# A change to a kernel

A Trainium2 kernel in raw Bass. Each change is traced through the code before it is run; then its result is given, and at the end why.

## The inputs

From the reference program:

~~~python
kernel_name = 'mk_adaln_d2_jaxref_r8_ba14d4'
~~~

The reference program's inputs, by name, type and shape:

~~~text
L0_attn_x: float32 [32, 256, 128]
L0_attn_Wq: float32 [128, 128]
L0_attn_Wk: float32 [128, 128]
L0_attn_Wv: float32 [128, 128]
L0_attn_Wo: float32 [128, 128]
L0_attn_ln_g: float32 [128]
L0_attn_ln_b: float32 [128]
L0_attn_head_scales: float32 [8]
L0_attn_head_dirs: float32 [8, 3]
L0_ffn_gate_w: bfloat16 [32, 128]
L0_ffn_bias: float32 [32]
L0_ffn_W1: bfloat16 [32, 128, 64]
L0_ffn_W3: bfloat16 [32, 128, 64]
L0_ffn_W2: bfloat16 [32, 64, 128]
L0_ffn_sw1: bfloat16 [64, 128]
L0_ffn_sw3: bfloat16 [64, 128]
L0_ffn_sw2: bfloat16 [128, 64]
L0_c: float32 [32, 128]
L0_wmod: float32 [128, 768]
L1_attn_Wk: float32 [128, 128]
L1_attn_bk: float32 [128]
L1_attn_Wq: float32 [128, 128]
L1_attn_bq: float32 [128]
L1_attn_Wv: float32 [128, 128]
L1_attn_bv: float32 [128]
L1_attn_Wbeta: float32 [16, 128]
L1_attn_bbeta: float32 [16]
L1_attn_conv_k: float32 [128, 4]
L1_attn_conv_q: float32 [128, 4]
L1_attn_conv_v: float32 [128, 4]
L1_attn_rms_w: float32 [8]
L1_attn_Wout: float32 [128, 128]
L1_attn_bout: float32 [128]
L1_ffn_norm_scale: float32 [128]
L1_ffn_w_router: float32 [8, 128]
L1_ffn_w_up: float32 [8, 704, 128]
L1_ffn_w_down: float32 [8, 128, 352]
L1_c: float32 [32, 128]
L1_wmod: float32 [128, 768]
~~~

## The kernel

This version passes the check below. Parts that the changes do not touch are left out, as marked.

~~~python
from contextlib import ExitStack
import numpy as np
import concourse.bass as bass
from concourse import mybir
F32 = mybir.dt.float32
BF16 = mybir.dt.bfloat16
U32 = mybir.dt.uint32
ALU = mybir.AluOpType
ACT = mybir.ActivationFunctionType
AX = mybir.AxisListType
B, T, D = 32, 256, 128
N = B * T
LN_EPS = 1e-5
RMS_EPS = 1e-6
CH = 512
NCH = N // CH
BPC = CH // T
H0, DH0 = 8, 16
GROUPS, PER = 2, 4
SLOT = 32
KB = T // SLOT
NEG = -1e30
SCALE0 = 1.0 / DH0 ** 0.5
GEO_D = 3
# ... lines 25 to 30 left out
def constants():
    p = np.arange(128)
    quad, slot = p // SLOT, p % SLOT
# ... lines 34 to 36 left out
    f["mean"] = np.full((128, 128), 1.0 / 128)
    half = DH0 // 2
    inv = (1.0 / np.float32(10000.0) ** (np.arange(0, DH0, 2, dtype=np.float32) / np.float32(DH0))).astype(np.float32)
    freqs = np.outer(np.arange(T, dtype=np.float32), inv).astype(np.float32).astype(np.float64)
    cos, sin = np.zeros((128, T)), np.zeros((128, T))
    for i in range(128):
        cos[i] = np.cos(freqs[:, i % half])
        sin[i] = np.sin(freqs[:, i % half]) * (-1 if i % DH0 < half else 1)
# ... lines 45 to 52 stand in the diff
    f["by_head"] = (p % H1)[:, None] == np.arange(H1)[None, :]
    m = np.arange(SLOT)
    for half in range(2):
        f[f"head_sum{half}"] = (h[:, None] == (m % H1)[None, :]) & (m // H1 == half)[None, :]
    f["less_own"] = -1.0 * (p[:, None] % DH1 == np.arange(DH1)[None, :])
    t = np.arange(1, T + 1, dtype=np.float64)
    f["step"] = np.broadcast_to(t, (128, T))
    at = 128 * np.arange(T // 128)[None, :] + p[:, None] + 1.0
# ... lines 61 to 64 left out
    f["row_no"] = p[:, None]
    f["tile_no"] = np.broadcast_to(np.arange(N // 128, dtype=np.float64), (128, N // 128))
    f["past"] = N + p[:, None]
    tile, choice = np.meshgrid(np.arange(N // 128), np.arange(K1), indexing="ij")
    f["choice_row"] = 128.0 * (tile + choice * (N // 128) + 1.0).reshape(1, -1) + p[:, None]
    f = {k: np.ascontiguousarray(v, dtype=np.float32) for k, v in f.items()}
    b = {}
    b["spread_bf"] = (p % (2 * SLOT) < SLOT)[:, None] & (slot[:, None] == slot[None, :])
# ... lines 73 to 78 stand in the diff
    at, out = 0, {}
    for k, v in tables.items():
        out[k] = (at, at + v.shape[1])
        at += v.shape[1]
    return out, at
class Named(dict):
    def __getattr__(self, name):
# ... lines 86 to 88 left out
class Scope(ExitStack):
# ... lines 90 to 92 left out
    def sb(self, name, shape, dt=F32):
        return self.enter_context(self.nc.sbuf_tensor(f"{self.name}_{name}", shape, dt))
    def ps(self, name, shape=(128, 512), dt=F32):
        return self.enter_context(self.nc.psum_tensor(f"{self.name}_{name}", list(shape), dt))
    def sems(self, names, tag=""):
        made = {n: self.nc.alloc_semaphore(f"{self.name}_{n}{tag}") for n in names.split()}
        self.taken += made.values()
        return Named(made)
# ... lines 101 to 112 left out
def refine_roots(nc, dve, y, t, v, made, at):
    if at:
        dve.wait_ge(made, at)
    nc.vector.scalar_tensor_tensor(t, y, Rstd.CUBE, y, ALU.mult, ALU.mult).then_inc(made, 1)
    dve.wait_ge(made, at + 1)
    nc.vector.tensor_tensor(t, t, v, ALU.mult).then_inc(made, 1)
    dve.wait_ge(made, at + 2)
    nc.vector.scalar_tensor_tensor(t, t, -1.25 / Rstd.CUBE, t, ALU.add, ALU.mult).then_inc(made, 1)
    dve.wait_ge(made, at + 3)
    nc.vector.scalar_tensor_tensor(y, t, 1.875, y, ALU.add, ALU.mult).then_inc(made, 1)
    dve.wait_ge(made, at + 4)
    nc.vector.scalar_tensor_tensor(t, y, -0.5, y, ALU.mult, ALU.mult).then_inc(made, 1)
# ... lines 125 to 129 left out
def load_phase(nc, dram, g):
# ... lines 131 to 133 left out
    with Scope(nc, "load") as s:
        rows = s.sb("rows", [128, 4, PAR, TILES, D])
        unit = s.sb("unit", [128, PAR, TILES, D])
# ... lines 137 to 162 left out
        both = range(PAR)
# ... lines 164 to 245 left out
        def _(act):
            def modulate(i):
                for par in both:
# ... lines 249 to 252 left out
                    for j in range(BPC):
                        b = batch(i, par, j)
                        last = nc.scalar.activation(h[:, i % 3, par, j * T:(j + 1) * T], channel[par][:, j * T:(j + 1) * T],
                                                    ACT.Identity, scale=g.mod[:, 0, 1, bass.ds(b, 1)],
                                                    bias=g.mod[:, 0, 0, bass.ds(b, 1)])
                    last.then_inc(k[par].modulated, 1)
            def norm2(i):
                run = i + 1
                act.wait_ge(c.shift, run + 1)
                for par in both:
# ... lines 263 to 265 left out
                    for r in range(TILES):
                        j = SIDE + par * TILES + r
                        last = nc.scalar.activation(unit2[:, par, r, :], token[par][:, 128 * r:128 * r + 128], ACT.Identity,
                                                    scale=y[:, run % 2, j:j + 1], bias=shift[:, run % 2, j:j + 1])
                    last.then_inc(k[par].unit2, 1)
            def affine(i):
                for par in both:
                    act.wait_ge(k[par].by_channel2, i + 1)
                    nc.scalar.activation(g.xnT[:, cols(i, par)], channel2[par][:, :], ACT.Identity,
                                         scale=ln[:, 0:1], bias=ln[:, 1:2]).then_inc(k[par].xn, 1)
# ... lines 276 to 369 left out
        def _(pool):
            def norm(i, run, first):
                pool.wait_ge(c.shift, run + 1)
                for par in both:
# ... lines 374 to 376 left out
                    for r in range(TILES):
                        j = first + par * TILES + r
                        last = nc.gpsimd.tensor_scalar(unit[:, par, r, :], rows[:, i % 4, par, r, :], y[:, run % 2, j:j + 1],
                                                       shift[:, run % 2, j:j + 1], ALU.mult, ALU.add)
                    last.then_inc(k[par].unit, 1)
            norm(0, 0, 0)
            norm(1, 0, SIDE)
            for i in range(0, LAST - 1):
                norm(i + 2, i + 1, 0)
UNITS = (((6, 0, 256), (7, 256, 256)), ((4, 0, 192), (5, 192, 192), (0, 384, 64), (1, 448, 64)), ((2, 0, 128), (3, 128, 128)))
# ... lines 387 to 401 stand in the diff
        tk = s.sb("tk", [128, 2, T])
        q = s.sb("q", [128, 2, T])
        kk = s.sb("k", [128, 2, T])
# ... lines 405 to 420 stand in the diff
        aoT = s.sb("aoT", [128, KB, PAIRS, DH0])
        ao = s.sb("ao", [128, T])
        gated = s.sb("gated", [128, T])
# ... lines 424 to 440 stand in the diff
            sp.dma_start(dirs[:, :, :], dram["dirs"]).then_inc(k.w_in, 16)
            sp.dma_start(wo[:, :], dram["wo"]).then_inc(k.w_in, 16)
            sp.dma_start(hs[:, :], dram["hs"]).then_inc(k.w_in, 16)
        @block.tensor
        def _(pe):
            pe.wait_ge(k.w_in, 64)
# ... lines 447 to 453 stand in the diff
                if b > 2:
                    pe.wait_ge(k.gated, b - 2)
                project(k_wide_ps[:, 0:T], 2, b)
                project(k_wide_ps[:, T:2 * T], 3, b).then_inc(k.k_made, 1)
            def front_geo(b, par):
                if b == 0:
                    pe.wait_ge(k.signed, 2)
                pe.wait_ge(k.tq, b + 1)
                pe.wait_ge(k.q_ready, b + 1)
                nc.tensor.matmul(q_rows_ps[:, 0:T], dirs[:, 0, :], q[:, par, :], start=True, stop=True)
# ... lines 464 to 481 stand in the diff
                        rows = slice(HALF * gr, HALF * gr + HALF)
                        two = S[:, gr, c - size:c + size].rearrange("p (n j) -> p n j", n=2)
                        nc.tensor.matmul(two[:, :, size - 2 * SLOT:size], g.t("spread_bf")[rows, :],
                                         g.t("mask_pair")[rows, :].rearrange("p (n j) -> p n j", n=2),
                                         start=n == odd[0][0], stop=False, skip_group_check=True, tile_position=(HALF * gr, 0))
                for n, c, size in UNITS[u]:
                    for gr in both:
                        rows = slice(HALF * gr, HALF * gr + HALF)
                        seen = SLOT * (n + 1) if n in TRIMMED else size
# ... lines 491 to 504 stand in the diff
                pe.wait_ge(k.v_diag, GROUPS * (b + 1))
                pe.wait_ge(k.out_turned, b)
# ... lines 507 to 520 stand in the diff
            scores(0, 0, 0)
            scores(0, 0, 1)
            for b in range(B):
                par = b % 2
                more = b + 1 < B
# ... lines 526 to 599 stand in the diff
            def front_qk(b):
                dve.wait_ge(k.q_ready, b)
                dve.wait_ge(k.q_made, b + 1)
                nc.vector.tensor_tensor(tq[:, :, :].rearrange("p s t -> p (s t)"), q_rows_ps[:, :], g.t("rope"), ALU.mult)\
                    .then_inc(k.tq, 1)
                dve.wait_ge(k.k_ready, b)
                dve.wait_ge(k.k_made, b + 1)
                nc.vector.tensor_tensor(tk[:, :, :].rearrange("p s t -> p (s t)"), k_wide_ps[:, :], g.t("rope"), ALU.mult)\
                    .then_inc(k.tk, 1)
            def front_v(b):
# ... lines 610 to 651 stand in the diff
                nc.vector.transpose(oT[:, :].rearrange("p o n i -> p (o n i)"), O[:, :, :].rearrange("p o t -> p (o t)"))\
                    .then_inc(k.out_turned, 1)
            def reciprocals(b):
                dve.wait_ge(k.out_turned, b + 1)
                nc.vector.reciprocal(coef[:, :, :].rearrange("p o n -> p (o n)"), oT[:, :, :, DH0].rearrange("p o n -> p (o n)"))\
                    .then_inc(k.recip, 1)
            def turn_mixed(b):
                dve.wait_ge(k.combined, b + 1)
                dve.wait_ge(k.out_made, b)
                nc.vector.transpose(ao[:, :], aoT[:, :, :, :].rearrange("p n o d -> p (n o d)")).then_inc(k.mixed_turned, 1)
            nc.vector.memset(v_diag[:, :, :, :, :], 0.0).then_inc(k.cleared, 1)
# ... lines 663 to 714 stand in the diff
        @block.gpsimd
        def _(pool):
            def diagonal(out, rows, mask, heads, size):
                return nc.gpsimd.tensor_tensor(out, rows[:, :, None, :].to_broadcast([128, KB, heads, size]),
                                               mask[:, None, :, None].to_broadcast([128, KB, heads, size]), ALU.mult)
            def combine(b):
                pool.wait_ge(k.recip, b + 1)
                nc.gpsimd.tensor_tensor(coef[:, :, :], coef[:, :, :],
                                        share[:, :, :].rearrange("p o s -> p (o s)")[:, :, None].to_broadcast([128, 2 * PAIRS, KB]),
                                        ALU.mult).then_inc(k.coef, 1)
                pool.wait_ge(k.coef, b + 1)
                pool.wait_ge(k.combined, b)
                nc.gpsimd.tensor_tensor(scaled[:, :, :, :].rearrange("p o n d -> p (o n) d"),
                                        oT[:, :, :, 0:DH0].rearrange("p o n d -> p (o n) d"),
                                        coef[:, :, :].rearrange("p o n -> p (o n)")[:, :, None].to_broadcast([128, 2 * PAIRS * KB, DH0]),
                                        ALU.mult).then_inc(k.scaled, 1)
                pool.wait_ge(k.scaled, b + 1)
                if b > 0:
                    pool.wait_ge(k.mixed_turned, b)
                kinds = scaled[:, :, :, :].rearrange("p (o s) n d -> p o s n d", s=2)
                nc.gpsimd.tensor_tensor(aoT[:, :, :, :].rearrange("p n o d -> p o n d"), kinds[:, :, 0], kinds[:, :, 1], ALU.add)\
                    .then_inc(k.combined, 1)
            def add_turned(b, par):
                pool.wait_ge(k.tq, b + 1)
                if b > 1:
                    pool.wait_ge(k.rows_made, b - 1)
                    pool.wait_ge(k.q_diag, b - 1)
                nc.gpsimd.tensor_tensor(q[:, par], tq[:, 0], tq[:, 1], ALU.add).then_inc(k.q_ready, 1)
# ... lines 743 to 751 stand in the diff
                pool.wait_ge(k.geo_weighed, b)
                for gr in both:
                    diagonal(v_diag[:, gr, :, :, 0:DH0], v_rows[:, :, gr, :], g.t("own_in_pair"), 2, DH0).then_inc(k.v_diag, 1)
            def spread_queries(b, par):
# ... lines 756 to 810 stand in the diff
class Chain:
    def __init__(self, eng, sem, per, it):
        self.eng, self.sem, self.per, self.it, self.n = eng, sem, per, it, 0
    def __call__(self, ins, wait=True):
        ins.then_inc(self.sem, 1)
        self.n += 1
        assert self.n <= self.per
# ... lines 818 to 822 left out
ROW = D + E0
def route_phase(nc, dram, g):
    SIDE = PAR * TILES
    CHOICES = SIDE * K0
# ... lines 827 to 830 left out
    with Scope(nc, "route") as s:
        gate_w = s.sb("gate_w", [128, E0], BF16)
        gate_wf = s.sb("gate_wf", [128, E0])
        bias = s.sb("bias", [128, E0])
        iota = s.sb("iota", [128, CAP], BF16)
        before = s.sb("before", [128, 128], BF16)
        ones = s.sb("ones", [128, 128], BF16)
# ... lines 838 to 840 left out
        unit = s.sb("unit", [128, PAR * CH])
# ... lines 842 to 846 left out
        rows = s.sb("rows", [128, 2, SIDE, ROW])
        score = s.sb("score", [128, 2, SIDE, E0])
# ... lines 849 to 860 left out
        own = s.sb("own", [128, SIDE, K0, E0])
        slot = s.sb("slot", [128, CHOICES])
        off = s.sb("off", [128, CHOICES, CAP], BF16)
        by_slot = s.sb("by_slot", [128, CHOICES, CAP], BF16)
# ... lines 865 to 877 left out
        pair = lambda i: bass.ds(i * (PAR * CH), PAR * CH)
# ... lines 879 to 965 left out
        def _(act):
# ... lines 967 to 970 left out
            def modulate(i):
                act.wait_ge(c.unit, i + 1)
                for j in range(PAR * BPC):
                    b = i * (PAR * BPC) + j
                    last = nc.scalar.activation(g.xnT[:, bass.ds(b * T, T)], unit[:, j * T:(j + 1) * T], ACT.Identity,
                                                scale=g.mod[:, 0, 4, bass.ds(b, 1)], bias=g.mod[:, 0, 3, bass.ds(b, 1)])
# ... lines 977 to 988 left out
            def weigh(i):
                at = i % 2
# ... lines 991 to 1038 left out
            nc.vector.tensor_copy(before[:, :], g.t("before")).then_inc(c.consts, 1)
            nc.vector.tensor_copy(ones[:, :], g.t("ones")).then_inc(c.consts, 1)
# ... lines 1041 to 1137 left out
def experts_phase(nc, dram, g):
    LAST = E0 // PAR - 1
    AHEAD = 8
    with Scope(nc, "exp") as s:
# ... lines 1142 to 1145 left out
        rows = s.sb("rows", [128, E0 * ROW])
# ... lines 1147 to 1152 left out
        turned = s.ps("turned")
# ... lines 1154 to 1180 left out
        def _(pe):
            def turn(i):
# ... lines 1183 to 1188 left out
            def make_up(i):
# ... lines 1190 to 1192 left out
                for half in range(2):
                    for par in range(PAR):
                        at = (half * PAR + par) * 128
# ... lines 1196 to 1285 left out
def project_phase(nc, dram, g):
# ... lines 1287 to 1291 left out
    with Scope(nc, "proj") as s:
# ... lines 1293 to 1295 left out
        bias = s.sb("bias", [128, 4])
# ... lines 1297 to 1315 left out
        front = [s.ps(f"front{par}") for par in range(PAR)]
        made = [s.ps(f"made{n}") for n in range(4)]
# ... lines 1318 to 1327 left out
        both = range(PAR)
# ... lines 1329 to 1333 left out
        def unit(i, par):
            return g.vT[:, cols(i, par)].rearrange("p (r c) -> p r c", c=D)
# ... lines 1336 to 1728 left out
def delta_phase(nc, dram, g):
    COLS = B * DH1
    HALF = B // 2
# ... lines 1732 to 1734 left out
    QUAD = 4
# ... lines 1736 to 1738 left out
    AHEAD = 3
# ... lines 1740 to 1744 left out
        A = s.sb("A", [128, 8, COLS])
# ... lines 1746 to 2020 left out
def mix_phase(nc, dram, g):
# ... lines 2022 to 2032 left out
    with Scope(nc, "mix") as s:
# ... lines 2034 to 2047 left out
        unit = s.sb("unit", [128, PAR, TILES, D])
        h4 = s.sb("h4", [128, PAR, CH])
        rows = s.sb("rows", [128, 2, PAR, TILES, K1, ROW1])
        ids = s.sb("ids", [128, N // 128, K1], U32)
        slot = s.sb("slot", [128, N // 128 * K1], U32)
# ... lines 2053 to 2062 left out
        before = s.sb("before", [128, 128], BF16)
        ones = s.sb("ones", [128, 128], BF16)
        score = s.sb("score", [128, SIDE, E1])
# ... lines 2066 to 2076 left out
        own = s.sb("own", [128, SIDE, K1, E1])
# ... lines 2078 to 2080 left out
        front = [s.ps(f"front{par}") for par in range(PAR)]
# ... lines 2082 to 2094 left out
        both = range(PAR)
# ... lines 2096 to 2322 left out
            nc.vector.tensor_copy(before[:, :], g.t("before")).then_inc(c.consts, 1)
            nc.vector.tensor_copy(ones[:, :], g.t("ones")).then_inc(c.consts, 1)
# ... lines 2325 to 2460 left out
                table(nc.vector.tensor_tensor_scan(ends[:, :], g.t("ones")[:, 0:E1], used[:, :], 0.0, ALU.mult, ALU.add), wait=False)
# ... lines 2462 to 2501 left out
        def _(pool):
# ... lines 2503 to 2515 left out
            def send(i):
# ... lines 2517 to 2528 left out
                for par in both:
                    pool.wait_ge(k[par].rows_read, i + 1)
                    for j in range(TILES):
                        for n in range(K1):
                            at = (first + par * TILES + j) * K1 + n
# ... lines 2534 to 2542 left out
def ffn_phase(nc, dram, g):
    P = len(HC)
    RING = 16
    AHEAD = 2
    BEHIND = 2
    WIDE = P * 128
    with Scope(nc, "ffn") as s:
# ... lines 2550 to 2561 left out
        def _(sp):
            for n in range(TILES1):
                row = nc.sync.value_load(g.tile_row[0:1, n:n + 1], min_val=0, max_val=E1 * CAP1 + (E1 - 1) * 128)
# ... lines 2565 to 2576 left out
        def _(pe):
            def turn(n):
# ... lines 2579 to 2677 left out
def combine_phase(nc, dram, g, out):
    DEEP = 4
    with Scope(nc, "comb") as s:
        rows = s.sb("rows", [128, DEEP, K1, TILES, D])
# ... lines 2682 to 2701 left out
        def _(pe):
            def turn(c):
# ... lines 2704 to 2734 left out
        def _(dve):
            def add(c):
                dve.wait_ge(rows_in[c % DEEP], 32 * (c // DEEP + 1))
                if c > 1:
                    dve.wait_ge(k.turned, c - 1)
                nc.vector.tensor_tensor(mixed[:, c % 2], rows[:, c % DEEP, 0], rows[:, c % DEEP, 1], ALU.add).then_inc(k.mixed, 1)
            def gate(c):
                dve.wait_ge(k.turned, c + 1)
# ... lines 2743 to 2757 left out
def launch_arrays(inputs):
# ... lines 2759 to 2767 left out
    out["ln"] = np.stack([a["L0_attn_ln_g"], a["L0_attn_ln_b"]], 1)
    def packed(w):
        return w.reshape((GROUPS, PER, DH0) + w.shape[1:]).swapaxes(0, 1).reshape(w.shape)
    half = DH0 // 2
    turn = np.concatenate([np.arange(half, DH0), np.arange(half)])
    turned = lambda w: w.reshape(H0, DH0, D)[:, turn].reshape(D, D)
    wq, wk, wv = (a[f"L0_attn_W{n}"] for n in "qkv")
# ... lines 2775 to 2791 stand in the diff
    out["sw13"] = np.stack([a["L0_ffn_sw1"].T, a["L0_ffn_sw3"].T], 1)
    out["sw2"] = a["L0_ffn_sw2"].T
    out["w13"] = np.concatenate([a["L0_ffn_W1"], a["L0_ffn_W3"]], 2).transpose(1, 0, 2)
    out["w2"] = a["L0_ffn_W2"].transpose(1, 0, 2)
    out["w1_qkv"] = np.stack([a[f"L1_attn_W{n}"].T for n in "kqv"], 1)
    out["w_beta"] = a["L1_attn_Wbeta"].T
    out["b1"] = np.stack([a[f"L1_attn_b{n}"] for n in "kqv"] + [np.repeat(a["L1_attn_bbeta"], DH1)], 1)
    out["taps"] = np.stack([a[f"L1_attn_conv_{n}"] for n in "kqv"], 1)
    out["v_taps"] = a["L1_attn_conv_v"].T.reshape(1, -1)
    at = np.arange(D)
# ... lines 2802 to 2810 left out
def build(nc, dram, out):
# ... lines 2812 to 2814 left out
    with ExitStack() as ctx:
# ... lines 2816 to 2818 left out
        def t(name):
            if name in cols:
                return g.tab[:, cols[name][0]:cols[name][1]]
            return g.tab_bf[:, cols_bf[name][0]:cols_bf[name][1]]
        g.t = t
        g.mod = ctx.enter_context(nc.sbuf_tensor("mod", [128, 2, 6, B], F32))
# ... lines 2825 to 2827 left out
        g.rows = nc.dram_tensor("rows", (N + CAP, ROW), F32, kind="Internal").ap()
# ... lines 2829 to 2842 left out
        g.bT = rates.enter_context(nc.sbuf_tensor("bT", [128, N], F32))
# ... lines 2844 to 2849 left out
        g.tile_row = ctx.enter_context(nc.sbuf_tensor("tile_row", [128, TILES1], mybir.dt.int32))
# ... lines 2851 to 2866 left out
~~~

## The check

Each version is built for the chip and then run in the instruction-level simulator with its race detector on. The run must end, and the outputs must be finite and agree with the reference within bounds. A version can fail by a data race, a semaphore race, a deadlock, NaN or inf, wrong values, a read of memory that it has not written, or a refusal by the build. The simulator fills memory that was never written with NaN and refuses most reads of bytes that still belong to an earlier tile.

## Change 1, to the kernel above

~~~diff
--- before.py
+++ after.py
@@ -45,8 +45,14 @@
     f["rope"] = np.concatenate([cos, sin], axis=1)
     f["own_in_pair"] = (quad % 2)[:, None] == np.arange(2)[None, :]
     f["own_scaled"] = SCALE0 * ((p // DH0 % PER)[:, None] == np.arange(PER)[None, :])
-    f["scan_start"] = np.where(slot < GROUPS, 1.0, -3e38)[:, None]
-    f["mask_own"] = np.where(slot[:, None] < np.arange(SLOT)[None, :], NEG, 0.0)
+    row = p % (2 * SLOT)
+    rate, bound = row < PER, (row >= PER) & (row < 3 * PER)
+    f["scan_start"] = np.where(rate, 1.0, -3e38)[:, None]
+    f["scan_cap"] = np.broadcast_to(np.where(rate, 1.0, 3e38)[:, None], (128, T))
+    f["row_cap"] = np.where(rate, 3e38, 0.0)[:, None]
+    f["rate_row"], f["bound_row"] = rate[:, None], bound[:, None]
+    head = np.where(rate, row, np.where(bound, (row - PER) // 2, -1))
+    f["own_row"] = head[:, None] == np.arange(PER)[None, :]
     h = p // DH1
     f["same_head"] = h[:, None] == h[None, :]
     f["to_head"] = h[:, None] == (p % H1)[None, :]
@@ -73,6 +79,7 @@
     late = slot[:, None] < np.arange(2 * SLOT)[None, :]
     own, none = np.where(late, NEG, 0.0), np.zeros((128, SLOT))
     b["mask_pair"] = np.concatenate([own, none, own[:, 0:SLOT]], axis=1)
+    b["mask_turned"] = np.tile(np.where(slot[:, None] > np.arange(SLOT)[None, :], NEG, 0.0), (1, 2))
     b = {k: np.ascontiguousarray(v, dtype=np.float32) for k, v in b.items()}
     return f, b
 def table_columns(tables):
@@ -387,15 +394,18 @@
 TURNS = ((6, 0), (4, 1), (0, 1), (2, 2))
 TURNED_BEFORE = (1, 3, 4)
 TRIMMED = (4, 6)
-NU = len(UNITS)
+WIDE = tuple(T - SLOT * n for n in range(KB))
+GEO_A, GEO_B, GEO_C = ((0, 0), (1, 256), (7, 480)), ((2, 0), (3, 192), (4, 352)), ((5, 256), (6, 352))
+GEO_AT = {**{n: c for n, c in GEO_A}, **{n: 512 + c for n, c in GEO_B}, **{n: 992 + c - 256 for n, c in GEO_C}}
+A, B_, C = 3, 4, 5
+NU = 5
 PAIRS, HALF = PER // 2, 2 * SLOT
-BOUND = GROUPS
 PAIR_OFF = [SLOT * (2 * (n // 2) * (n // 2 + 1) + n % 2 * (2 * (n // 2) + 2)) for n in range(KB + 1)]
 def attention_phase(nc, dram, g):
     with Scope(nc, "attn") as s:
         w = s.sb("w", [128, 5, 128])
         wo = s.sb("wo", [128, 128])
-        dirs = s.sb("dirs", [128, 2 + GROUPS, 128])
+        dirs = s.sb("dirs", [128, 2, 128])
         hs = s.sb("hs", [128, PAIRS])
         share = s.sb("share", [128, PAIRS, 2])
         tq = s.sb("tq", [128, 2, T])
@@ -405,16 +415,14 @@
         q_diag = s.sb("q_diag", [128, 2, KB, PER, SLOT])
         v_rows = s.sb("v_rows", [128, KB, GROUPS, DH0])
         v_diag = s.sb("v_diag", [128, GROUPS, KB, 2, SLOT])
-        geo_rows = s.sb("geo_rows", [128, 2, T])
+        key_rows = s.sb("key_rows", [128, T])
+        key_diag = s.sb("key_diag", [128, 2, KB, PER, SLOT])
         run_max = s.sb("run_max", [128, T])
-        geo_cols = s.sb("geo_cols", [128, 2, KB, SLOT])
-        kp_wide = s.sb("kp_wide", [128, 2, GROUPS, KB, SLOT])
-        geo_own = s.sb("geo_own", [128, 2, GROUPS, KB, SLOT])
+        query_rows = s.sb("query_rows", [128, 2, T])
         mx = s.sb("mx", [128, GROUPS, KB])
         p_att = s.sb("p_att", [128, GROUPS, PAIR_OFF[KB]])
-        PITCH = T + SLOT
-        p_geo = s.sb("p_geo", [128, GROUPS, KB * PITCH])
-        turned = s.sb("turned", [128, 2, GROUPS, KB * T])
+        p_geo = s.sb("p_geo", [128, GROUPS, sum(WIDE)])
+        turned = s.sb("turned", [128, GROUPS, KB * T])
         oT = s.sb("oT", [128, PAIRS, 2 * KB, SLOT])
         coef = s.sb("coef", [128, PAIRS * 2, KB])
         scaled = s.sb("scaled", [128, PAIRS * 2, KB, DH0])
@@ -424,17 +432,20 @@
         score = [s.ps(f"score{i}", (128, GROUPS, 2 * T)) for i in range(2)]
         q_rows_ps, k_wide_ps = (s.ps(name) for name in ("q_rows", "k_wide"))
         O = s.ps("out", (128, PAIRS, 2 * T))
-        k = s.sems("w_in cleared signed ones share_ready q_made k_made v_made rows_made kp_made tq tk q_ready k_ready q_diag v_turned"
-                   " v_diag rows_copied kp_copied ran_max bounds_made cols_turned geo_cols geo_own own_exp geo_exp"
-                   " att_turned geo_turned att_weighed geo_weighed recip coef scaled combined out_turned mixed_turned out_made gated"
+        k = s.sems("w_in cleared signed ones share_ready q_made k_made v_made rows_made tq tk q_ready k_ready q_diag v_turned"
+                   " v_diag keys_copied key_diag ran_max moving"
+                   " att_turned att_weighed geo_weighed recip coef scaled combined out_turned mixed_turned out_made gated"
                    " x_done")
-        by_slot = [s.sems("scored max_read att_exp", n) for n in range(2)]
+        by_unit = [s.sems("made max_read exped", n) for n in range(NU + 1)]
         block = s.block()
         tokens = lambda b: bass.ds(b * T, T)
         both = range(GROUPS)
-        def unit(b, u):
-            at = NU * b + u
-            return score[at % 2], by_slot[at % 2], at // 2
+        def buffer(b, u):
+            return score[(NU * b + min(u, NU * (u != C) + 2 * (u == C))) % 2]
+        def wait_buffer(engine, b, u):
+            earlier, of = divmod(NU * b + u - 2, NU)
+            if earlier >= 0:
+                engine.wait_ge(by_unit[C if of == 2 else of].exped, earlier + 1)
         @block.sync
         def _(sp):
             sp.dma_start(w[:, :, :], dram["w_attn"]).then_inc(k.w_in, 16)
@@ -447,7 +458,8 @@
             def project(out, n, b):
                 return nc.tensor.matmul(out, w[:, n, :], g.xnT[:, tokens(b)], start=True, stop=True)
             def front_qk(b):
-                pe.wait_ge(k.rows_copied, b)
+                pe.wait_ge(k.keys_copied, b)
+                pe.wait_ge(k.moving, b)
                 project(q_rows_ps[:, 0:T], 0, b)
                 project(q_rows_ps[:, T:2 * T], 1, b).then_inc(k.q_made, 1)
                 pe.wait_ge(k.v_turned, b)
@@ -464,18 +476,14 @@
                 pe.wait_ge(k.tk, b + 1)
                 pe.wait_ge(k.k_ready, b + 1)
                 nc.tensor.matmul(q_rows_ps[:, T:2 * T], dirs[:, 1, :], kk[:, par, :], start=True, stop=True).then_inc(k.rows_made, 1)
-                for gr in both:
-                    last = nc.tensor.matmul(k_wide_ps[:, gr * T:(gr + 1) * T], dirs[:, 2 + gr, :], kk[:, par, :],
-                                            start=True, stop=True)
-                last.then_inc(k.kp_made, 1)
             def front_v(b):
-                pe.wait_ge(k.kp_copied, b + 1)
+                pe.wait_ge(k.tk, b + 1)
                 project(k_wide_ps[:, 0:T], 4, b).then_inc(k.v_made, 1)
             def scores(b, par, u):
-                S, by, turn = unit(b, u)
+                S = buffer(b, u)
                 pe.wait_ge(k.q_diag, b + 1)
                 pe.wait_ge(k.k_ready, b + 1)
-                pe.wait_ge(by.att_exp, turn)
+                wait_buffer(pe, b, u)
                 odd = UNITS[u][1::2]
                 for n, c, size in odd:
                     for gr in both:
@@ -491,14 +499,40 @@
                         last = nc.tensor.matmul(S[:, gr, c:c + seen], q_diag[rows, par, n], kk[rows, par, 0:seen],
                                                 start=False, stop=n == UNITS[u][-1][0], skip_group_check=True,
                                                 tile_position=(HALF * gr, 0))
-                last.then_inc(by.scored, 1)
+                last.then_inc(by_unit[u].made, 1)
+            def geo(b, par, u, parts):
+                S = buffer(b, u)
+                pe.wait_ge(k.moving, b + 1)
+                pe.wait_ge(k.key_diag, b + 1)
+                if u != C:
+                    wait_buffer(pe, b, u)
+                starts = [c for _, c in parts]
+                for group in (starts[0:2], starts[2:]):
+                    for gr in both:
+                        rows = slice(HALF * gr, HALF * gr + HALF)
+                        apart = group[1] - group[0] if len(group) == 2 else SLOT
+                        if group:
+                            own = S[:, gr, group[0]:group[0] + len(group) * apart].rearrange("p (n j) -> p n j", n=len(group))
+                            nc.tensor.matmul(own[:, :, 0:SLOT], g.t("spread_bf")[rows, :],
+                                             g.t("mask_turned")[rows, 0:len(group) * SLOT].rearrange("p (n j) -> p n j", j=SLOT),
+                                             start=u != C and group[0] == starts[0], stop=False, skip_group_check=True,
+                                             tile_position=(HALF * gr, 0))
+                for n, c in parts:
+                    for gr in both:
+                        rows = slice(HALF * gr, HALF * gr + HALF)
+                        last = nc.tensor.matmul(S[:, gr, c:c + WIDE[n]], key_diag[rows, par, n], query_rows[rows, par, SLOT * n:T],
+                                                start=False, stop=n == parts[-1][0], skip_group_check=True,
+                                                tile_position=(HALF * gr, 0))
+                last.then_inc(by_unit[u].made, 1)
             def weigh(kind):
                 for n in range(KB):
                     for pair in range(PAIRS):
                         rows = slice(HALF * pair, HALF * pair + HALF)
                         for gr in both:
+                            weights = p_geo[rows, gr, GEO_AT[n]:GEO_AT[n] + WIDE[n]] if kind else \
+                                turned[rows, gr, n * T + SLOT * n:(n + 1) * T]
                             last = nc.tensor.matmul(O[HALF * gr:HALF * gr + HALF, pair, kind * T + SLOT * n:kind * T + T],
-                                                    v_diag[rows, gr, n], turned[rows, kind, gr, n * T + SLOT * n:(n + 1) * T],
+                                                    v_diag[rows, gr, n], weights,
                                                     start=n == 0, stop=n == KB - 1, tile_position=(HALF * pair, HALF * gr))
                 return last
             def weigh_att(b):
@@ -507,14 +541,14 @@
                 pe.wait_ge(k.att_turned, len(TURNS) * (b + 1))
                 weigh(0).then_inc(k.att_weighed, 1)
             def weigh_geo(b):
-                pe.wait_ge(k.geo_turned, b + 1)
+                pe.wait_ge(by_unit[B_].exped, b + 1)
                 weigh(1).then_inc(k.geo_weighed, 1)
             def mix(b):
                 pe.wait_ge(k.v_turned, min(b + 2, B))
                 pe.wait_ge(k.mixed_turned, b + 1)
                 nc.tensor.matmul(k_wide_ps[:, T:2 * T], wo[:, :], ao[:, :], start=True, stop=True).then_inc(k.out_made, 1)
             front_qk(0)
-            pe.wait_ge(k.cleared, 4)
+            pe.wait_ge(k.cleared, 3)
             pe.wait_ge(k.ones, PER)
             front_geo(0, 0)
             front_v(0)
@@ -526,74 +560,65 @@
                 if more:
                     front_qk(b + 1)
                 scores(b, par, 2)
-                if b > 0:
-                    weigh_geo(b - 1)
+                geo(b, par, C, GEO_C)
+                geo(b, par, A, GEO_A)
                 if more:
                     front_geo(b + 1, 1 - par)
+                    front_v(b + 1)
+                geo(b, par, B_, GEO_B)
+                if more:
                     scores(b + 1, 1 - par, 0)
-                    front_v(b + 1)
                     scores(b + 1, 1 - par, 1)
                 weigh_att(b)
                 if b > 0:
                     mix(b - 1)
-            weigh_geo(B - 1)
+                weigh_geo(b)
             mix(B - 1)
         @block.scalar
         def _(act):
-            act.wait_ge(k.cleared, 4)
-            def own_exps(b, par):
-                act.wait_ge(k.geo_own, 3 * (b + 1))
-                act.wait_ge(k.geo_turned, b)
-                nc.scalar.activation(p_geo[:, :, :].rearrange("p g (n i) -> p g n i", i=PITCH)[:, :, :, 0:SLOT], geo_own[:, par], ACT.Exp)\
-                    .then_inc(k.own_exp, 1)
-            def geo_exps(b, par, pair):
-                act.wait_ge(k.geo_cols, b + 1)
-                act.wait_ge(k.kp_copied, b + 1)
-                for n in (2 * pair, 2 * pair + 1):
-                    if n > 0:
-                        for gr in both:
-                            last = nc.scalar.activation(p_geo[:, gr, n * T:n * T + SLOT * n],
-                                                        kp_wide[:, par, gr, 0:n, :].rearrange("p n i -> p (n i)"), ACT.Exp,
-                                                        scale=geo_cols[:, par, n, gr:gr + 1],
-                                                        bias=geo_cols[:, par, n, BOUND + 2 * gr:BOUND + 2 * gr + 1])
-                last.then_inc(k.geo_exp, 1)
+            act.wait_ge(k.cleared, 3)
+            def geo_exps(b, u, parts):
+                S = buffer(b, u)
+                act.wait_ge(by_unit[u].made, b + 1)
+                act.wait_ge(k.geo_weighed, b)
+                c = parts[0][1]
+                at, size = GEO_AT[parts[0][0]], sum(WIDE[n] for n, _ in parts)
+                nc.scalar.activation(p_geo[:, :, at:at + size], S[:, :, c:c + size], ACT.Exp).then_inc(by_unit[u].exped, 1)
             def att_exps(b, u):
-                S, by, turn = unit(b, u)
+                S = buffer(b, u)
                 if b > 0:
                     act.wait_ge(k.att_turned, len(TURNS) * (b - 1) + TURNED_BEFORE[u])
-                act.wait_ge(by.max_read, turn + 1)
+                act.wait_ge(by_unit[u].max_read, b + 1)
                 for n, c, _ in UNITS[u]:
                     for gr in both:
                         last = nc.scalar.activation(p_att[:, gr, PAIR_OFF[n]:PAIR_OFF[n] + SLOT * (n + 1)],
                                                     S[:, gr, c:c + SLOT * (n + 1)], ACT.Exp, bias=mx[:, gr, n:n + 1])
-                last.then_inc(by.att_exp, 1)
-            def front(b, par):
-                act.wait_ge(k.rows_made, b + 1)
-                act.wait_ge(k.bounds_made, b)
-                nc.scalar.activation(geo_rows[:, :, :].rearrange("p s t -> p (s t)"), q_rows_ps[:, :], ACT.Copy)\
-                    .then_inc(k.rows_copied, 1)
-                act.wait_ge(k.kp_made, b + 1)
-                nc.scalar.activation(kp_wide[:, par].rearrange("p g n i -> p (g n i)"), k_wide_ps[:, :], ACT.Copy)\
-                    .then_inc(k.kp_copied, 1)
+                last.then_inc(by_unit[u].exped, 1)
+            def copy_keys(b):
+                act.wait_ge(k.moving, b + 1)
+                act.wait_ge(k.key_diag, b)
+                nc.scalar.activation(key_rows[:, :], q_rows_ps[:, T:2 * T], ACT.Identity, scale=g.t("rate_row")[:, 0:1],
+                                     bias=g.t("bound_row")[:, 0:1]).then_inc(k.keys_copied, 1)
             def gate(b):
                 act.wait_ge(k.out_made, b + 1)
                 act.wait_ge(k.x_done, b)
                 nc.scalar.activation(gated[:, :], k_wide_ps[:, T:2 * T], ACT.Copy, scale=g.mod[:, 0, 2, bass.ds(b, 1)])\
                     .then_inc(k.gated, 1)
-            front(0, 0)
+            copy_keys(0)
+            att_exps(0, 0)
+            att_exps(0, 1)
             for b in range(B):
-                par = b % 2
-                for u in range(NU):
-                    att_exps(b, u)
-                own_exps(b, par)
-                geo_exps(b, par, 0)
+                att_exps(b, 2)
+                geo_exps(b, C, GEO_C)
+                geo_exps(b, A, GEO_A)
+                geo_exps(b, B_, GEO_B)
                 if b + 1 < B:
-                    front(b + 1, 1 - par)
-                geo_exps(b, par, 1)
-                geo_exps(b, par, 2)
-                geo_exps(b, par, 3)
+                    copy_keys(b + 1)
+                    att_exps(b + 1, 0)
                 if b > 0:
                     gate(b - 1)
+                if b + 1 < B:
+                    att_exps(b + 1, 1)
             gate(B - 1)
         @block.vector
         def _(dve):
@@ -610,42 +635,31 @@
                 dve.wait_ge(k.v_made, b + 1)
                 dve.wait_ge(k.v_diag, GROUPS * b)
                 nc.vector.transpose(v_rows[:, :, :, :].rearrange("p n g d -> p (n g d)"), k_wide_ps[:, 0:T]).then_inc(k.v_turned, 1)
-            def front_extremes(b):
-                dve.wait_ge(k.rows_copied, b + 1)
-                dve.wait_ge(k.cols_turned, b)
-                kp = geo_rows[:, 1, :]
-                nc.vector.tensor_tensor_scan(run_max[:, :], kp, kp, g.t("scan_start"), ALU.max, ALU.max).then_inc(k.ran_max, 1)
-            def front_cols(b, par):
-                dve.wait_ge(k.bounds_made, b + 1)
+            def front_moving(b, par):
+                dve.wait_ge(k.rows_made, b + 1)
+                dve.wait_ge(k.moving, b)
+                kp = q_rows_ps[:, T:2 * T]
+                nc.vector.tensor_tensor_scan(run_max[:, :], kp, g.t("scan_cap"), g.t("scan_start"), ALU.max, ALU.min).then_inc(k.ran_max, 1)
+                dve.wait_ge(k.ran_max, b + 1)
                 if b > 1:
-                    dve.wait_ge(k.geo_exp, KB // 2 * (b - 1))
-                nc.vector.transpose(geo_cols[:, par].rearrange("p n i -> p (n i)"), run_max[:, :]).then_inc(k.cols_turned, 1)
-                dve.wait_ge(k.cols_turned, b + 1)
-                low = geo_cols[:, par, :, BOUND:BOUND + 2 * GROUPS].rearrange("p n (g s) -> p n g s", s=2)
-                nc.vector.tensor_tensor(low[:, :, :, 0], low[:, :, :, 0], low[:, :, :, 1], ALU.min).then_inc(k.geo_cols, 1)
+                    dve.wait_ge(by_unit[B_].made, b - 1)
+                nc.vector.scalar_tensor_tensor(query_rows[:, par, :], q_rows_ps[:, 0:T], g.t("row_cap")[:, 0:1], run_max[:, :],
+                                               ALU.min, ALU.mult).then_inc(k.moving, 1)
             def read_max(b, u):
-                S, by, turn = unit(b, u)
-                dve.wait_ge(by.scored, turn + 1)
+                S = buffer(b, u)
+                dve.wait_ge(by_unit[C if u == 2 else u].made, b + 1)
                 for n, c, size in UNITS[u][0::2]:
                     last = nc.vector.tensor_reduce(mx[:, :, n:n + 2], S[:, :, c:c + 2 * size].rearrange("p g (n j) -> p g n j", n=2),
                                                    AX.X, ALU.max, negate=True)
-                last.then_inc(by.max_read, 1)
-            def by_key(kind, n):
-                keys = turned[:, kind].rearrange("p g (j q) -> p g j q", q=T)
+                last.then_inc(by_unit[u].max_read, 1)
+            def by_key(n):
+                keys = turned[:, :, :].rearrange("p g (j q) -> p g j q", q=T)
                 return keys[:, :, 0:n + 2, SLOT * n:SLOT * n + 2 * SLOT].rearrange("p g j (n i) -> p g n j i", n=2)
             def turn_att(b, n, u):
-                _, by, turn = unit(b, u)
-                dve.wait_ge(by.att_exp, turn + 1)
+                dve.wait_ge(by_unit[u].exped, b + 1)
                 dve.wait_ge(k.att_weighed, b)
-                nc.vector.transpose(by_key(0, n), p_att[:, :, PAIR_OFF[n]:PAIR_OFF[n + 2]]
+                nc.vector.transpose(by_key(n), p_att[:, :, PAIR_OFF[n]:PAIR_OFF[n + 2]]
                                     .rearrange("p g (n j i) -> p g n j i", n=2, i=SLOT)).then_inc(k.att_turned, 1)
-            def turn_geo(b, pair):
-                n = 2 * pair
-                dve.wait_ge(k.own_exp, b + 1)
-                dve.wait_ge(k.geo_exp, KB // 2 * b + pair + 1)
-                dve.wait_ge(k.geo_weighed, b)
-                return nc.vector.transpose(by_key(1, n), p_geo[:, :, n * T:(n + 2) * T]
-                                           .rearrange("p g (n j i) -> p g n j i", n=2, i=SLOT)[:, :, :, 0:n + 2, :])
             def turn_out(b):
                 dve.wait_ge(k.combined, b)
                 dve.wait_ge(k.geo_weighed, b + 1)
@@ -663,52 +677,42 @@
             nc.vector.memset(mx[:, :, :], 0.0).then_inc(k.cleared, 1)
             nc.vector.memset(p_att[:, :, :], 0.0).then_inc(k.cleared, 1)
             front_qk(0)
-            dve.wait_ge(k.cleared, 4)
+            dve.wait_ge(k.cleared, 3)
             for h in range(PER):
                 nc.vector.memset(v_diag[SLOT * h:SLOT * h + SLOT, :, :, h % 2, DH0:DH0 + 1], 1.0).then_inc(k.ones, 1)
             dve.wait_ge(k.w_in, 64)
             nc.vector.tensor_copy(share[:, :, 1], hs[:, :]).then_inc(k.share_ready, 1)
             nc.vector.tensor_scalar(share[:, :, 0], hs[:, :], -1.0, 1.0, ALU.mult, ALU.add).then_inc(k.share_ready, 1)
             for kind in range(2):
-                minus = dirs[:, kind, :].rearrange("p (h i) -> p h i", i=SLOT)[:, :, BOUND:BOUND + 2 * GROUPS]
-                minus = minus.rearrange("p h (g s) -> p h g s", s=2)[:, :, :, kind]
+                minus = dirs[:, kind, :].rearrange("p (g r) -> p g r", r=HALF)[:, :, PER:3 * PER]
+                minus = minus.rearrange("p g (h s) -> p g h s", s=2)[:, :, :, kind]
                 nc.vector.tensor_scalar(minus, minus, -1.0, None, ALU.mult).then_inc(k.signed, 1)
-            front_extremes(0)
+            front_moving(0, 0)
             front_v(0)
-            front_cols(0, 0)
             read_max(0, 0)
             read_max(0, 1)
             for b in range(B):
                 par = b % 2
                 more = b + 1 < B
                 if b > 0:
-                    turn_geo(b - 1, 3).then_inc(k.geo_turned, 1)
+                    turn_out(b - 1)
+                    reciprocals(b - 1)
                 if more:
                     front_qk(b + 1)
                 read_max(b, 2)
                 turn_att(b, *TURNS[0])
-                if b > 0:
-                    turn_out(b - 1)
                 turn_att(b, *TURNS[1])
-                if b > 0:
-                    reciprocals(b - 1)
+                if more:
+                    front_moving(b + 1, 1 - par)
                 turn_att(b, *TURNS[2])
-                if more:
-                    front_extremes(b + 1)
                 turn_att(b, *TURNS[3])
                 if more:
                     front_v(b + 1)
-                turn_geo(b, 0)
-                if more:
-                    front_cols(b + 1, 1 - par)
-                turn_geo(b, 1)
                 if b > 0:
                     turn_mixed(b - 1)
-                turn_geo(b, 2)
                 if more:
                     read_max(b + 1, 0)
                     read_max(b + 1, 1)
-            turn_geo(B - 1, 3).then_inc(k.geo_turned, 1)
             turn_out(B - 1)
             reciprocals(B - 1)
             turn_mixed(B - 1)
@@ -743,9 +747,7 @@
                 pool.wait_ge(k.tk, b + 1)
                 if b > 1:
                     for u in (1, 2):
-                        _, by, turn = unit(b - 2, u)
-                        pool.wait_ge(by.scored, turn + 1)
-                    pool.wait_ge(k.kp_made, b - 1)
+                        pool.wait_ge(by_unit[u].made, b - 1)
                 nc.gpsimd.tensor_tensor(kk[:, par], tk[:, 0], tk[:, 1], ALU.add).then_inc(k.k_ready, 1)
             def spread_values(b):
                 pool.wait_ge(k.v_turned, b + 1)
@@ -756,55 +758,37 @@
                 pool.wait_ge(k.q_ready, b + 1)
                 if b > 1:
                     for u in (1, 2):
-                        _, by, turn = unit(b - 2, u)
-                        pool.wait_ge(by.scored, turn + 1)
+                        pool.wait_ge(by_unit[u].made, b - 1)
                 diagonal(q_diag[:, par], q[:, par].rearrange("p (n i) -> p n i", i=SLOT), g.t("own_scaled"), PER, SLOT)\
                     .then_inc(k.q_diag, 1)
             def add(b):
                 pool.wait_ge(k.gated, b + 1)
                 x = g.xT[:, tokens(b)]
                 nc.gpsimd.tensor_tensor(x, x, gated[:, :], ALU.add).then_inc(k.x_done, 1)
-            def bounds(b):
-                pool.wait_ge(k.rows_copied, b + 1)
-                pool.wait_ge(k.ran_max, b + 1)
-                nc.gpsimd.tensor_tensor(run_max[:, :], run_max[:, :], geo_rows[:, 0, :], ALU.mult).then_inc(k.bounds_made, 1)
-            def own_blocks(b, par):
-                shape = [128, GROUPS, KB, SLOT]
-                rate = geo_cols[:, par, :, 0:GROUPS].rearrange("p n g -> p g n")[:, :, :, None].to_broadcast(shape)
-                bound = geo_cols[:, par, :, BOUND:BOUND + 2 * GROUPS].rearrange("p n (g s) -> p g n s", s=2)[:, :, :, 0:1]\
-                    .to_broadcast(shape)
-                pool.wait_ge(k.geo_cols, b + 1)
-                pool.wait_ge(k.kp_copied, b + 1)
+            def spread_keys(b, par):
+                pool.wait_ge(k.keys_copied, b + 1)
                 if b > 1:
-                    pool.wait_ge(k.own_exp, b - 1)
-                nc.gpsimd.tensor_tensor(geo_own[:, par], kp_wide[:, par], rate, ALU.mult).then_inc(k.geo_own, 1)
-                pool.wait_ge(k.geo_own, 3 * b + 1)
-                nc.gpsimd.tensor_tensor(geo_own[:, par], geo_own[:, par], bound, ALU.add).then_inc(k.geo_own, 1)
-                pool.wait_ge(k.geo_own, 3 * b + 2)
-                nc.gpsimd.tensor_tensor(geo_own[:, par], geo_own[:, par], g.t("mask_own")[:, None, None, :].to_broadcast(shape),
-                                        ALU.add).then_inc(k.geo_own, 1)
-            nc.gpsimd.memset(p_geo[:, :, :], 0.0).then_inc(k.cleared, 1)
+                    pool.wait_ge(by_unit[B_].made, b - 1)
+                diagonal(key_diag[:, par], key_rows[:, :].rearrange("p (n i) -> p n i", i=SLOT), g.t("own_row"), PER, SLOT)\
+                    .then_inc(k.key_diag, 1)
             add_turned(0, 0)
             spread_queries(0, 0)
+            spread_keys(0, 0)
             pool.wait_ge(k.share_ready, 2)
-            bounds(0)
             pool.wait_ge(k.ones, PER)
-            own_blocks(0, 0)
             for b in range(B):
                 par = b % 2
                 more = b + 1 < B
                 if b > 1:
                     add(b - 2)
+                spread_values(b)
                 if more:
                     add_turned(b + 1, 1 - par)
                     spread_queries(b + 1, 1 - par)
-                spread_values(b)
-                if more:
-                    bounds(b + 1)
                 if b > 0:
                     combine(b - 1)
                 if more:
-                    own_blocks(b + 1, 1 - par)
+                    spread_keys(b + 1, 1 - par)
             add(B - 2)
             combine(B - 1)
             add(B - 1)
@@ -2775,17 +2759,14 @@
     out["w_attn"] = np.stack([w.T for w in (wq, turned(wq), wk, turned(wk), packed(wv))], 1)
     to_head = np.arange(H0).reshape(GROUPS, PAIRS, 2).swapaxes(1, 2)
     out["wo"] = a["L0_attn_Wo"].T.reshape(H0, DH0, D)[to_head.reshape(-1)].reshape(D, D)
-    dirs = np.zeros((H0, DH0, 2 + GROUPS, PER, SLOT), np.float32)
+    dirs = np.zeros((H0, DH0, 2, GROUPS, HALF), np.float32)
     for gr in range(GROUPS):
         for h in range(PER):
             head = gr * PER + h
             to = a["L0_attn_head_dirs"][head]
-            dirs[head, :GEO_D, 0, h, gr] = to
-            for at in (BOUND + 2 * gr, BOUND + 2 * gr + 1):
-                dirs[head, :GEO_D, 0, h, at] = to
-                dirs[head, :GEO_D, 1, h, at] = to
-            dirs[head, :GEO_D, 2 + gr, h, :] = to[:, None]
-    out["dirs"] = dirs.reshape(128, 2 + GROUPS, 128)
+            for at in (h, PER + 2 * h, PER + 2 * h + 1):
+                dirs[head, :GEO_D, :, gr, at] = to[:, None]
+    out["dirs"] = dirs.reshape(128, 2, 128)
     out["hs"] = np.repeat(a["L0_attn_head_scales"][to_head].reshape(2 * GROUPS, 1, PAIRS), SLOT, 1).reshape(D, PAIRS)
     out["gate_w"] = a["L0_ffn_gate_w"].T
     out["gate_bias"] = a["L0_ffn_bias"][None, :]
~~~

### Trace

1. Hunks in order.
 - Constants: `mask_own` goes; `scan_cap` (256 columns), `row_cap`, `rate_row`, `bound_row`, `own_row` (4) and bf16 `mask_turned` (64) come.
 - Globals: `WIDE`, `GEO_A/B/C`, `GEO_AT`, `A, B_, C = 3, 4, 5`, `NU = 5`; `BOUND` goes.
 - SBUF: `dirs` shrinks to 2 kinds; `key_rows`, `key_diag`, `query_rows` come; `geo_rows`, `geo_cols`, `kp_wide`, `geo_own` go; `p_geo` and `turned` shrink.
 - Semaphores: `by_unit` (6×3) replaces `by_slot`; `moving`, `keys_copied`, `key_diag` are new.
 - PE: new `geo` matmuls into `score`; `weigh` reads `p_geo` directly; `weigh_geo(b)` moves into trip b.
 - ACT: `geo_exps` from PSUM, `copy_keys`.
 - DVE: `front_moving`; geo transposes go.
 - Pool: `spread_keys`; `bounds`, `own_blocks` and the `p_geo` memset go; `spread_values` moves earlier.
 - Host: the `dirs` layout.

2. Columns. `WIDE` is 256,224,192,160,128,96,64,32, sum 1152. GEO_A fills 0–256, 256–480, 480–512. GEO_B fills 0–192, 192–352, 352–480. GEO_C fills 256–352, 352–416, beside unit 2, which uses 0–256. `GEO_AT` gives A 0,256,480; B 512,704,864; C 992,1088, ending at 1152. No overlap, and the three exps write every byte of `p_geo`, so the removed memset leaves no unwritten read.

3. Buffers. `buffer(b, C)` uses index 5b+2, the same as unit 2; the others use 5b+u. `wait_buffer` waits for index 5b+u-2: u=0 waits A of b-1 (`exped` ≥ b), u=1 waits B_ of b-1, u=2 waits unit 0 of b, A waits unit 1 of b, B_ waits C of b. At b=0, u=0 and 1 give earlier=-1 and skip. C's exp follows unit 2's exps on ACT, which the Trainium skill's PSUM page calls strict FIFO, so C's count covers both readers.

4. Does C lose unit 2's data or add onto stale data? Unit 2's first mask matmul has start=True in each `gr` bank, with 128 output partitions, clearing all bits of the bank. C uses `start=u != C and ...`, hence False: its mask at 256–288 and 352–384 meets clear bits and overwrites, then the key matmuls add there and overwrite elsewhere. That is the rule the PSUM page states. A and B_ start once per bank, on `group[0] == starts[0]`; column 480 (or 352) is then masked without start. The empty second group of C is skipped by `if group`. Each row tile `HALF*gr` has its own bank.

5. Can DVE read unit 2 while PE writes C in that bank? `read_max` waits `by_unit[C if u == 2 else u].made`, which C raises last. ACT waits `max_read`, so DVE is out before ACT enters. The bank is handed over in turn.

6. Is the arithmetic the same? Rows 0–3 of each 64 are rates and rows 4–11 are bound pairs. Scan for rate rows: min(max(kp,1),1)=1, so query = q. For bound rows the cap 3e38 leaves the running maximum. `minus` negates s=0 in the query kind and s=1 in the key kind, giving min(-r,0)·max(kp) and min(r,0)·max(-kp); with keys of 1 they sum to minus the bound, for either sign of r. `key_rows` is kp, 1 or 0. The other rows have zero dirs: kp=0, query min(0,0)·0=0. The exponent is r·kp minus its causal maximum, at most 0 apart from rounding. `mask_turned` is NEG where key slot > query slot, right for key rows on partitions. Partition h·32+j matches `v_diag[rows, gr, n]`. The host assignment is (3,2) from (3,1), which broadcasts.

7. Operand rules. Scan: in0 from PSUM, in1 and start from SBUF. `scalar_tensor_tensor`: one PSUM tensor, one SBUF tensor and an SBUF pointer. The VectorE limit of one PSUM tensor holds. `copy_keys` uses [128,1] fp32 scale and bias. Pool touches only SBUF in `spread_keys`.

8. `q_rows_ps`: PE `front_geo(b)` writes after `tq`; DVE reads after `rows_made`; ACT copies after `moving` b+1; the next `front_qk(b+1)` waits `keys_copied` b+1 and `moving` b+1. No two engines meet there. `query_rows[par]` is rewritten after `by_unit[B_].made` ≥ b-1, the last reader of b-2; `key_diag[par]` likewise. `key_rows` waits `key_diag` ≥ b.

9. Does dropping `kp_made` expose `kk`? `add_turned` first waits `rows_made` b-1, raised by the matmul that reads `kk`, plus units 1 and 2 `made`. Closed on the same Pool queue.

10. `k_wide_ps`: `front_v(b+1)` waits `tk` b+2. `mix(b-1)` waits only `v_turned` b+1, though v(b+1) has been issued. Could DVE still read that bank? It also waits `mixed_turned` ≥ b, and DVE issues `turn_mixed(b-1)` after `front_v(b+1)`; strict FIFO closes it. `front_qk(b+1)` waits `gated` b-1, covering `mix(b-2)`. At the end, `mix(B-1)` needs `combine(B-1)`, behind Pool's `add(B-2)`, which waits `gated` B-1.

11. `p_geo`, `v_diag`, `O`: exps wait `geo_weighed` b; `weigh_geo(b)` waits B_'s `exped` b+1, and ACT runs C, A, B_ in that order. `spread_values(b)` waits `geo_weighed` b, after `weigh_att(b-1)` on PE. `weigh_att(b)` waits `out_turned` b. `weigh(1)` starting in the shared bank clears bits, not finished data.

12. Deadlock, first trips. `cleared` gets three increments (`v_diag`, `mx`, `p_att`), matching 3. PE `front_geo(0)` needs `signed` and `q_ready`; DVE sets `signed` before `front_moving(0,0)`; then `copy_keys(0)`, `spread_keys(0)`. Pool's `share_ready` is already raised by DVE. Nothing runs backwards.

13. Middle trip b. DVE `turn_out(b-1)` needs `weigh_geo(b-1)`, which ended PE's previous trip after `mix(b-2)`, itself needing DVE's `turn_mixed(b-2)` of that previous trip. PE `front_geo(b+1)` follows A, which needs `att_exps(b,1)` from ACT's previous trip; that sits after `gate(b-2)`, which needs `mix(b-2)`. Pool `add_turned(b+1)` follows `spread_values(b)`, needing `front_v(b)` and `weigh_geo(b-1)`, both earlier. DVE `front_moving(b+1)` then `copy_keys(b+1)` then `spread_keys(b+1)` all point forwards. Last trip: `weigh_geo(B-1)`, `turn_out`, `reciprocals`, `add(B-2)`, `combine`, `turn_mixed`, `mix`, `gate`, `add` form a line.

14. Space. Attention shrinks by tens of KiB. The global tables grow by 231 fp32 columns and 64 bf16, about 1 KiB, under every phase; the other phases' totals stand in left-out lines. PSUM stays at 2×2+2+2=8 banks. Semaphores are about 51, below the 256 on the core, of which some are reserved.

15. Weighing: no fault found. The riskiest new access is C accumulating into unit 2's bank; `start=u != C and ...` and the wait on `by_unit[C].made` close it. What remains is table growth in unprinted phases. The forecast is a pass.

Verdict before the run: it passes the check (chance of passing: 83 in 100).

### Result

The version passed the check.

## Why change 1 passed

A near version failed with a data race:

~~~text
PsumBankConflict: PSUM bank conflict (core 0): DVE READ(attn_q_rows) and the earlier Activation READ(attn_q_rows) both use PSUM bank 4, partitions 0-31, and nothing orders them: the earlier instruction is Activation instruction #114 and engine DVE is only synchronized with Activation instructions through #113.
Prior Instruction I-6388 : ACT Activation wait:S[attn_key_diag]>=0 out=[dt.float32@attn_key_rows_set:[[256, 128], [1, 256]]] in=[dt.float32@attn_q_rows_set+256:[[512, 128], [1, 256]], dt.float32@tables_sb_set+1161:[[2353, 128], [1, 1]], dt.float32@tables_sb_set+1160:[[2353, 128], [1, 1]], 0] func=ActivationFunctionType.Identity  update:S[attn_keys_copied]++1
[cut]
~~~

From that version to this one:

~~~diff
--- before.py
+++ after.py
@@ -596,5 +596,5 @@
                 last.then_inc(by_unit[u].exped, 1)
             def copy_keys(b):
-                act.wait_ge(k.rows_made, b + 1)
+                act.wait_ge(k.moving, b + 1)
                 act.wait_ge(k.key_diag, b)
                 nc.scalar.activation(key_rows[:, :], q_rows_ps[:, T:2 * T], ACT.Identity, scale=g.t("rate_row")[:, 0:1],
@@ -648,5 +648,5 @@
             def read_max(b, u):
                 S = buffer(b, u)
-                dve.wait_ge(by_unit[u].made, b + 1)
+                dve.wait_ge(by_unit[C if u == 2 else u].made, b + 1)
                 for n, c, size in UNITS[u][0::2]:
                     last = nc.vector.tensor_reduce(mx[:, :, n:n + 2], S[:, :, c:c + 2 * size].rearrange("p g (n j) -> p g n j", n=2),
~~~

The place most easily broken is PSUM tensor `q_rows_ps`, which two engines read in the same stretch. In `front_moving`, DVE reads `q_rows_ps[:, T:2 * T]` in the scan and `q_rows_ps[:, 0:T]` in the `scalar_tensor_tensor`; in `copy_keys`, ACT reads the second half again.

The Trainium skill's PSUM page makes two engines on one bank and quadrant at once a collision, reads against reads included. The near version had ACT wait on `k.rows_made, b + 1`, the count DVE also waits on, so nothing ordered the two reads. The message shows exactly that: an ACT read of `attn_q_rows_set+256` into `attn_key_rows_set` and an unordered DVE read, bank 4. Its `wait:S[attn_key_diag]>=0` marks `copy_keys(0)`; the DVE side is cut, and is likely an instruction of `front_moving(0, 0)`.

Here `act.wait_ge(k.moving, b + 1)` holds ACT until the `scalar_tensor_tensor`, DVE's last read of that bank for `b`, has raised `k.moving`. The next DVE read, in `front_qk(b + 1)`, waits `q_made`, which PE raises after `pe.wait_ge(k.keys_copied, b)` with the new `b`. So the bank passes from DVE to ACT to PE and back. The rule comes from the skill page and the message; no chip run is shown.

The trace in hindsight. The forecast was right. Step 8 decided it: "ACT copies after `moving` b+1", with `front_qk(b+1)` held by `keys_copied` and `moving`, is the order whose absence failed the near version.

Step 14 miscounts: "about 51" semaphores is 50, from 32 in `k` plus 6 × 3 in `by_unit`; the conclusion stands. Its table growth recounts correctly as 263 − 32 = 231 fp32 columns and 64 bf16.

Step 14 left the other phases' space totals to left-out lines; the pass settles that they still build. Step 15 named accumulation into unit 2's bank as the riskiest access; the message shown points instead at `q_rows_ps`, which step 8 had closed. The repair also moved `read_max`'s wait for unit 2 to C's count, the point of step 5; the message does not report that bank, but with the older wait nothing held PE's C writes apart from DVE's read of it.

To carry over. When a change makes a second engine read a PSUM bank directly, check that waits order the two engines' reads, directly or through another engine, and not only each of them after the producer's write, since two reads of one bank and quadrant also collide.
